# Per-batch split of threshold-tile generation between the vector and scalar engines, with a reordered first-batch prologue

A Trainium2 kernel in raw Bass, reviewed for correctness before it was run.

## The reference

~~~python
import numpy as np
import jax
import jax.numpy as jnp
def _softmax(x, axis=-1):
    return jax.nn.softmax(x, axis=axis)
def _gelu(x):
    return jax.nn.gelu(x, approximate=True)
def _silu(x):
    return jax.nn.silu(x)
def _sigmoid(x):
    return jax.nn.sigmoid(x)
def _layernorm(x, axis=-1, eps=1e-05):
    m = jnp.mean(x, axis=axis, keepdims=True)
    v = jnp.var(x, axis=axis, keepdims=True)
    return (x - m) / jnp.sqrt(v + eps)
def _scatter_add(tgt, idx, src, axis=0):
    return tgt.at[idx].add(src)
def _segment_sum(src, seg, n):
    return jax.ops.segment_sum(src, seg, n)
kernel_name = 'mk_adj_preln_d1_adj_r2_5d5061'
def setup_inputs(seed: int=0):
    np.random.seed(seed)
    _w = jnp.asarray
    def _rec_inputs():
        import jax
        import jax.numpy as jnp
        _gk = jax.random.key(seed)
        x = -0.0005207 + 1.001 * jax.random.normal(jax.random.fold_in(_gk, 1), (8, 1024, 128), jnp.float32)
        _a = jax.random.bernoulli(jax.random.fold_in(_gk, 2), 0.00195312, (8, 1024, 1024))
        _a = jnp.logical_or(_a, jnp.swapaxes(_a, -1, -2))
        _a = jnp.logical_or(_a, jnp.eye(1024, dtype=bool))
        adj = _a.astype(jnp.int32)
        return (x, adj)
    x, adj = _rec_inputs()
    def _L0_gnn_setup():
        import jax, jax.numpy as jnp
        import numpy as np
        B, N, IN_F, OUT_F, H, NUM_EDGE_TYPES = (16, 256, 128, 128, 8, 50)
        HEAD_DIM = OUT_F // H
        LN_EPS = 1e-05
        key = jax.random.key(seed)
        ks = jax.random.split(key, 8)
        x = jax.random.normal(ks[0], (B, N, IN_F), dtype=jnp.float32)
        adj = jax.random.randint(ks[1], (B, N, N), 0, 2, dtype=jnp.int32)
        edge_types = jax.random.randint(ks[2], (B, N, N), 0, NUM_EDGE_TYPES, dtype=jnp.int32)
        W = jax.random.normal(ks[3], (IN_F, OUT_F), dtype=jnp.float32) / np.sqrt(IN_F)
        a1 = jax.random.normal(ks[4], (HEAD_DIM,), dtype=jnp.float32) / np.sqrt(HEAD_DIM)
        a2 = jax.random.normal(ks[5], (HEAD_DIM,), dtype=jnp.float32) / np.sqrt(HEAD_DIM)
        edge_emb = jax.random.normal(ks[6], (NUM_EDGE_TYPES, H), dtype=jnp.float32) * 0.02
        edge_emb = edge_emb.at[0].set(0.0)
        ln_gamma = jnp.ones((OUT_F,), dtype=jnp.float32)
        ln_beta = jnp.zeros((OUT_F,), dtype=jnp.float32)
        return {'x': x, 'adj': adj, 'edge_types': edge_types, 'W': W, 'a1': a1, 'a2': a2, 'edge_emb': edge_emb, 'ln_gamma': ln_gamma, 'ln_beta': ln_beta}
    _L0_gnn_all = _L0_gnn_setup()
    _L0_gnn_in = {k: v for k, v in _L0_gnn_all.items() if k in ('W', 'a1', 'a2', 'edge_emb', 'ln_gamma', 'ln_beta')}
    del _L0_gnn_all
    return {'x': x, 'adj': adj, 'L0_gnn_W': _L0_gnn_in['W'], 'L0_gnn_a1': _L0_gnn_in['a1'], 'L0_gnn_a2': _L0_gnn_in['a2'], 'L0_gnn_edge_emb': _L0_gnn_in['edge_emb'], 'L0_gnn_ln_gamma': _L0_gnn_in['ln_gamma'], 'L0_gnn_ln_beta': _L0_gnn_in['ln_beta']}
def reference(x, adj, L0_gnn_W, L0_gnn_a1, L0_gnn_a2, L0_gnn_edge_emb, L0_gnn_ln_gamma, L0_gnn_ln_beta):
    import jax
    import jax.numpy as jnp
    def _L0_gnn_ref(x, adj, edge_types, W, a1, a2, edge_emb, ln_gamma, ln_beta):
        import jax, jax.numpy as jnp
        import numpy as np
        B, N, IN_F, OUT_F, H, NUM_EDGE_TYPES = (16, 256, 128, 128, 8, 50)
        HEAD_DIM = OUT_F // H
        LN_EPS = 1e-05
        Bx, Nx, _ = x.shape
        Wh = (x @ W).reshape(Bx, Nx, H, HEAD_DIM)
        s1 = jnp.einsum('bnhd,d->bnh', Wh, a1)
        s2 = jnp.einsum('bnhd,d->bnh', Wh, a2)
        e = s1[:, :, None, :] + s2[:, None, :, :] + edge_emb[edge_types]
        e = jnp.where(e > 0, e, 0.2 * e)
        e = jnp.where((adj == 0)[..., None], jnp.float32(-1000000000.0), e)
        alpha = jax.nn.softmax(e, axis=2)
        h = jnp.einsum('bijh,bjhd->bihd', alpha, Wh).reshape(Bx, Nx, OUT_F)
        mu = jnp.mean(h, axis=-1, keepdims=True)
        var = jnp.mean(jnp.square(h - mu), axis=-1, keepdims=True)
        hn = (h - mu) * jax.lax.rsqrt(var + LN_EPS) * ln_gamma + ln_beta
        return jax.nn.elu(hn)
    h = jnp.maximum(_layernorm(x, axis=-1), 0.0)
    x = x + _L0_gnn_ref(h, adj, adj, L0_gnn_W, L0_gnn_a1, L0_gnn_a2, L0_gnn_edge_emb, L0_gnn_ln_gamma, L0_gnn_ln_beta)
    return x
_drawn_inputs = setup_inputs
def setup_inputs(seed=0):
    import zlib
    import numpy as np
    out = dict(_drawn_inputs(seed))
    spreads = {'L0_gnn_ln_gamma': (1.0, 0.2), 'L0_gnn_ln_beta': (0.0, 0.1)}
    factors = {'L0_gnn_edge_emb': 32.15}
    for name, (base, spread) in spreads.items():
        noise = np.random.default_rng([zlib.crc32(name.encode()), seed]).standard_normal(out[name].shape)
        drawn = base * np.exp(spread * noise) if base else spread * noise
        out[name] = jnp.asarray(drawn.astype(out[name].dtype))
    for name, factor in factors.items():
        out[name] = (out[name] * factor).astype(out[name].dtype)
    return out
~~~

## The kernel before

This version passed the check below.

~~~python
import numpy as np
import concourse.bass as bass
from concourse import mybir
from contextlib import ExitStack
F32 = mybir.dt.float32
BF16 = mybir.dt.bfloat16
FP8 = mybir.dt.float8e4
U32 = mybir.dt.uint32
U8 = mybir.dt.uint8
ALU = mybir.AluOpType
ACT = mybir.ActivationFunctionType
AX = mybir.AxisListType
def gat_block(nc, x, adj, W, a1, a2, edge_emb, gamma, beta, out):
    Bn, N, F = x.shape
    H = edge_emb.shape[1]
    DH = F // H
    P = 128
    T = N // P
    R = 4
    K = T // R
    V = DH + 1
    C = 2 * V
    PARTS = 3
    CP = PARTS * C
    PITCH = 128
    BANK = 512
    NG = 4
    SLOPE = 0.2
    EPS = 1e-5
    BIG = float(2 ** 60)
    RHO_CAP = 100.0
    DVE_UNITS = [1, 1, 1, 1, 0, 1, 0, 1]
    DVE_G = sum(DVE_UNITS)
    ACT_G = H * T - DVE_G
    s1_rows = nc.dram_tensor("s1_rows", (2, H, N), F32, kind="Internal").ap()
    ctx = ExitStack()
    with ctx:
        def sb(name, shape, dt):
            return ctx.enter_context(nc.sbuf_tensor(name, shape, dt))
        def pb(name, shape, dt):
            return ctx.enter_context(nc.psum_tensor(name, shape, dt))
        def sem(name):
            return ctx.enter_context(nc.semaphore(name))
        ident = sb("ident", [P, P], F32)
        ones = sb("ones", [2 * H, P], F32)
        minus_half = sb("minus_half", [P, T], F32)
        w_sb = sb("w_sb", [P, F], F32)
        a12 = sb("a12", [P, 2, DH], F32)
        wa_prod = sb("wa_prod", [P, 2, F], F32)
        w_s = sb("w_s", [P, 2 * H], F32)
        edge = sb("edge", [P, H], F32)
        gam = sb("gam", [P, F], F32)
        bet = sb("bet", [P, F], F32)
        x_ln = sb("x_ln", [P, T, F], F32)
        x_res = sb("x_res", [P, T, F], F32)
        stats = sb("stats", [P, T, 6], F32)
        mv = sb("mv", [P, T, 2], F32)
        var = sb("var", [P, T], F32)
        rs = sb("rs", [P, T], F32)
        xn = sb("xn", [P, T, F], F32)
        hT = sb("hT", [P, N], F32)
        hsum = sb("hsum", [P, 1], F32)
        hsum_rep = sb("hsum_rep", [P, P], F32)
        sn = sb("sn", [P, T, 2 * H], F32)
        thr = [sb(f"thr{p}", [P, T, H], F32) for p in range(2)]
        bigs2 = [sb(f"bigs2{p}", [P, T, H], F32) for p in range(2)]
        wsum = [sb(f"wsum{p}", [P, H, V], F32) for p in range(2)]
        sT = sb("sT", [H, N], F32)
        smax = sb("smax", [2 * H, 1], F32)
        smax_diag = sb("smax_diag", [2 * H, H], F32)
        m_bc = sb("m_bc", [P, H], F32)
        expo = sb("expo", [P, 3, T, H], F32)
        bd = sb("bd", [P, 2, T, H], F32)
        rho = [sb(f"rho{p}", [P, T, H], F32) for p in range(2)]
        s1bc = sb("s1bc", [P, H, N], F32)
        xp = [sb(f"xp{p}", [P, T, H, PARTS, C], F32) for p in range(2)]
        adj8 = sb("adj8", [P, T, N], U8)
        mask = [sb(f"mask{p}", [P, K, N], U32) for p in range(2)]
        g = sb("g", [P, NG, K, N], U32)
        sumg = [sb(f"sumg{p}", [P, T, H, C], F32) for p in range(2)]
        summ = [sb(f"summ{p}", [P, T, H * V], F32) for p in range(2)]
        lone = sb("lone", [P, T], F32)
        num = sb("num", [P, T * H, V], F32)
        rden = sb("rden", [P, T * H], F32)
        agg = sb("agg", [P, T, F], F32)
        stats2 = sb("stats2", [P, T, 6], F32)
        mv2 = sb("mv2", [P, T, 2], F32)
        var2 = sb("var2", [P, T], F32)
        rs2 = sb("rs2", [P, T], F32)
        e_out = sb("e_out", [P, T, F], F32)
        acc = [pb(f"acc{q}", [P, T, PITCH], F32) for q in range(2)]
        mps = pb("mps", [P, 2, BANK], F32)
        fps = pb("fps", [P, 2 * BANK], F32)
        mps_flat = mps[:, :, :].rearrange("p a c -> p (a c)")
        g8 = g[:, :, :, :].bitcast(FP8).rearrange("p n k (i r) -> p n k i r", r=R)
        mask8 = [m[:, :, :].bitcast(FP8).rearrange("p k (i r) -> p k i r", r=R) for m in mask]
        xp16 = [q[:, :, :, :, :].bitcast(BF16).rearrange("p t h a (c w) -> p t h a c w", w=2)[:, :, :, :, :, 1]
                for q in xp]
        adj_w = adj8[:, :, :].bitcast(F32)
        const_ld = sem("const_ld")
        x_ln_ld = sem("x_ln_ld")
        x_res_ld = sem("x_res_ld")
        adj_ld = sem("adj_ld")
        s1_st = sem("s1_st")
        s1bc_ld = [sem(f"s1bc_ld{q}") for q in range(H // 2)]
        out_st = sem("out_st")
        ident_zero = sem("ident_zero")
        consts = sem("consts")
        waits_met = sem("waits_met")
        ws_prod = sem("ws_prod")
        ws_done = sem("ws_done")
        ln_stats = sem("ln_stats")
        ln_mv = sem("ln_mv")
        ln_var = sem("ln_var")
        ln_rs = sem("ln_rs")
        ln_done = sem("ln_done")
        hT_ps = sem("hT_ps")
        hT_done = sem("hT_done")
        hrep_done = sem("hrep_done")
        s_ps = sem("s_ps")
        sT_ps = sem("sT_ps")
        s_kept = sem("s_kept")
        thr_done = sem("thr_done")
        wsum_done = sem("wsum_done")
        sT_done = sem("sT_done")
        smax_done = sem("smax_done")
        diag_done = sem("diag_done")
        m_ps = sem("m_ps")
        m_done = sem("m_done")
        expo_step = sem("expo_step")
        exp_done = sem("exp_done")
        wh_ps = sem("wh_ps")
        values_done = sem("values_done")
        rest1 = sem("rest1")
        xp_done = sem("xp_done")
        mask_ps = sem("mask_ps")
        mask_done = sem("mask_done")
        gen_act = sem("gen_act")
        gen_dve = sem("gen_dve")
        g_done = sem("g_done")
        acc_done = sem("acc_done")
        sumg_done = sem("sumg_done")
        mterm_ps = sem("mterm_ps")
        summ_done = sem("summ_done")
        p_sub = sem("p_sub")
        p_lone = sem("p_lone")
        p_rho = sem("p_rho")
        p_add = sem("p_add")
        p_fix = sem("p_fix")
        p_rden = sem("p_rden")
        p_agg = sem("p_agg")
        p_stats = sem("p_stats")
        p_mv = sem("p_mv")
        p_var = sem("p_var")
        p_rs = sem("p_rs")
        p_gam = sem("p_gam")
        p_z = sem("p_z")
        p_exp = sem("p_exp")
        p_y = sem("p_y")
        p_out = sem("p_out")
        def nodes(ap2d):
            return ap2d.rearrange("(k p r) f -> p k r f", k=K, p=P)
        def tiles(t):
            return t.rearrange("p (k r) f -> p k r f", k=K)
        def graph(ap, b):
            return ap[b, :, :] if isinstance(b, int) else ap[bass.ds(b, 1), :, :].rearrange("a n f -> (a n) f")
        block = ctx.enter_context(nc.Block())
        def settle(eng):
            eng.sem_inc(waits_met, 1)
        def is_zero(n):
            return isinstance(n, int) and n == 0
        def each_batch(eng, batch):
            batch(0, 0, True, False)
            with eng.Fori(0, Bn // 2 - 1) as i:
                batch(i * 2 + 1, 1, True, True)
                batch(i * 2 + 2, 0, True, True)
            batch(Bn - 1, 1, False, True)
        @block.sync
        def _(sp):
            sp.dma_start(x_ln[:, :, :].rearrange("p (k r) f -> p k r f", k=K), nodes(x[0, :, :])).then_inc(x_ln_ld, 16)
            sp.dma_start(w_sb[:, :], W).then_inc(const_ld, 16)
            for c, v in enumerate((a1, a2)):
                sp.dma_start(a12[:, c, :], v.rearrange("(a d) -> a d", a=1).broadcast_to([P, DH])).then_inc(const_ld, 16)
            sp.dma_start(edge[:, :], edge_emb[1:2, :].broadcast_to([P, H])).then_inc(const_ld, 16)
            for t_, v in ((gam, gamma), (bet, beta)):
                sp.dma_start(t_[:, :], v.rearrange("(a d) -> a d", a=1).broadcast_to([P, F])).then_inc(const_ld, 16)
            def scores_out(n, p):
                sp.wait_ge(sT_done, n + 1)
                sp.dma_start(s1_rows[p, :, :], sT[:, :]).then_inc(s1_st, 16)
                sp.wait_ge(s1_st, (n + 1) * 16)
                for q in range(H // 2):
                    if not is_zero(n):
                        sp.wait_ge(gen_act, (n - 1) * ACT_G + ACT_G - sum(T - u for u in DVE_UNITS[2 * q + 2:]))
                        settle(sp)
                        sp.wait_ge(gen_dve, (n - 1) * DVE_G + sum(DVE_UNITS[:2 * q + 2]))
                        settle(sp)
                    sp.dma_start(s1bc[:, 2 * q:2 * q + 2, :],
                                 s1_rows[p:p + 1, 2 * q:2 * q + 2, :].broadcast_to([P, 2, N])).then_inc(s1bc_ld[q], 16)
            def load_x_ln(n):
                sp.wait_ge(ln_done, n)
                sp.dma_start(tiles(x_ln[:, :, :]), nodes(graph(x, n))).then_inc(x_ln_ld, 16)
            def store_out(n):
                sp.wait_ge(p_out, n + 1)
                sp.dma_start(nodes(graph(out, n)), tiles(x_res[:, :, :])).then_inc(out_st, 16)
            def load_x_res(n):
                if not is_zero(n):
                    sp.wait_ge(out_st, n * 16)
                sp.dma_start(tiles(x_res[:, :, :]), nodes(graph(x, n))).then_inc(x_res_ld, 16)
            scores_out(0, 0)
            def batch(b, p, front, post):
                if front:
                    load_x_ln(b + 1)
                    scores_out(b + 1, 1 - p)
                if post:
                    store_out(b - 1)
                load_x_res(b)
            each_batch(sp, batch)
            store_out(Bn - 1)
            sp.wait_ge(out_st, Bn * 16)
        @block.gpsimd
        def _(pool):
            pool.memset(ident[:, :], 0.0).then_inc(ident_zero, 1)
            pool.memset(ones[:, :], 1.0).then_inc(consts, 1)
            pool.memset(minus_half[:, :], -0.5).then_inc(consts, 1)
            pool.wait_ge(ident_zero, 1)
            pool.affine_select(out=ident[:, :], in_=ident[:, :], compare_op=ALU.not_equal, fill=1.0, base=0,
                               pattern=[[-1, P]], channel_multiplier=1).then_inc(consts, 1)
            for w in wsum:
                pool.memset(w[:, :, DH:V], float(N)).then_inc(consts, 1)
            def load_adj(n):
                pool.dma_start(tiles(adj8[:, :, :]), nodes(graph(adj, n))).then_inc(adj_ld, 16)
            def inverse_roots(n, var_done, var_, rs_, done):
                pool.wait_ge(var_done, n + 1)
                pool.tensor_tensor(rs_[:, :], var_[:, :], minus_half[:, :], ALU.pow).then_inc(done, 1)
            load_adj(0)
            pool.wait_ge(consts, 5)
            inverse_roots(0, ln_var, var, rs, ln_rs)
            def batch(b, p, front, post):
                if front:
                    pool.wait_ge(mask_ps, (b + 1) * K)
                    load_adj(b + 1)
                if front:
                    inverse_roots(b + 1, ln_var, var, rs, ln_rs)
                if post:
                    inverse_roots(b - 1, p_var, var2, rs2, p_rs)
            each_batch(pool, batch)
            inverse_roots(Bn - 1, p_var, var2, rs2, p_rs)
        @block.tensor
        def _(pe):
            pe.wait_ge(consts, 5)
            def mask_transpose(n, k):
                if k:
                    pe.wait_ge(mask_done, n * K + k)
                else:
                    pe.wait_ge(adj_ld, (n + 1) * 16)
                    if not is_zero(n):
                        pe.wait_ge(summ_done, n * (T // 2))
                for t in range(T):
                    last = nc.tensor.transpose(mps_flat[:, t * P:(t + 1) * P], adj_w[:, t, k * P:(k + 1) * P], ident[:, :])
                last.then_inc(mask_ps, 1)
            def h_transpose(n):
                pe.wait_ge(ln_done, n + 1)
                if not is_zero(n):
                    pe.wait_ge(values_done, n * 4)
                for t in range(T):
                    last = nc.tensor.transpose(fps[:, t * P:(t + 1) * P], xn[:, t, :], ident[:, :])
                last.then_inc(hT_ps, 1)
            def scores(n):
                pe.wait_ge(hT_done, n + 1)
                if is_zero(n):
                    pe.wait_ge(ws_done, 2)
                for t in range(T):
                    nc.tensor.matmul(fps[:, t * 2 * H:(t + 1) * 2 * H], hT[:, t * P:(t + 1) * P], w_s[:, :],
                                     start=True, stop=True)
                pe.wait_ge(hrep_done, n + 1)
                nc.tensor.matmul(fps[:, P:2 * P], hsum_rep[:, :], w_sb[:, :], start=True, stop=True).then_inc(s_ps, 1)
            def scores_by_row(n):
                pe.wait_ge(s_kept, (n + 1) * 2)
                pe.wait_ge(wsum_done, n + 1)
                for t in range(T):
                    last = nc.tensor.transpose(fps[0:2 * H, t * P:(t + 1) * P], sn[:, t, :], ident[:, :])
                last.then_inc(sT_ps, 1)
            def largest(n):
                pe.wait_ge(diag_done, n + 1)
                nc.tensor.matmul(fps[:, 0:H], ones[:, :], smax_diag[:, :], start=True, stop=True).then_inc(m_ps, 1)
            def node_values(n):
                pe.wait_ge(m_done, n + 1)
                for t in range(T):
                    last = nc.tensor.matmul(fps[:, t * F:(t + 1) * F], hT[:, t * P:(t + 1) * P], w_sb[:, :],
                                            start=True, stop=True)
                last.then_inc(wh_ps, 1)
            def head(b, p, h):
                n = b * H + h
                pe.wait_ge(g_done, n + 1)
                if h >= 2 or not is_zero(b):
                    pe.wait_ge(sumg_done, n - 1)
                settle(pe)
                for t in range(T):
                    for j in range(T):
                        last = nc.tensor.matmul(acc[h % 2][:, t, 0:CP].rearrange("p (a c) -> p a c", a=PARTS),
                                                g8[:, h % NG, j // R, t * P:(t + 1) * P, j % R],
                                                xp16[p][:, j, h, :, :],
                                                start=(j == 0), stop=(j == T - 1))
                last.then_inc(acc_done, 1)
            def mterm(b, p, q):
                if q:
                    pe.wait_ge(summ_done, b * (T // 2) + q)
                else:
                    pe.wait_ge(mask_done, (b + 1) * K)
                settle(pe)
                for c in range(2):
                    t = 2 * q + c
                    for j in range(T):
                        last = nc.tensor.matmul(mps[:, c, 0:PARTS * H * V],
                                                mask8[p][:, j // R, t * P:(t + 1) * P, j % R],
                                                xp16[p][:, j, :, :, V:C].rearrange("p h a c -> p a h c"),
                                                start=(j == 0), stop=(j == T - 1))
                last.then_inc(mterm_ps, 1)
            h_transpose(0)
            scores(0)
            scores_by_row(0)
            largest(0)
            node_values(0)
            for k in range(K):
                mask_transpose(0, k)
            def batch(b, p, front, post):
                pe.wait_ge(xp_done, b + 1)
                for h in range(H):
                    head(b, p, h)
                    if front:
                        if h == 0:
                            h_transpose(b + 1)
                        elif h == 1:
                            scores(b + 1)
                        elif h == 2:
                            scores_by_row(b + 1)
                        elif h == 4:
                            largest(b + 1)
                            mask_transpose(b + 1, 0)
                        elif h == 5:
                            node_values(b + 1)
                        elif h == 6:
                            mask_transpose(b + 1, 1)
                    if h < T // 2:
                        mterm(b, p, h)
            each_batch(pe, batch)
        @block.scalar
        def _(act):
            def gen(b, p, h, between=None):
                n = b * H + h
                first = isinstance(b, int) and b == 0
                act.wait_ge(s1bc_ld[h // 2], (b + 1) * 16)
                if h == 0:
                    act.wait_ge(thr_done, (b + 1) * 2)
                if not (first and h < NG):
                    act.wait_ge(acc_done, n - NG + 1)
                settle(act)
                for j in range(DVE_UNITS[h], T):
                    if between and j == T // 2:
                        between()
                        settle(act)
                    nc.scalar.activation(g8[:, h % NG, j // R, :, j % R], s1bc[:, h, :], ACT.Relu,
                                         bias=bigs2[p][:, j, h:h + 1], scale=BIG, saturate=False).then_inc(gen_act, 1)
            def h_out(n):
                act.wait_ge(hT_ps, n + 1)
                nc.scalar.activation(hT[:, :], fps[:, :], ACT.Relu, accum_out=hsum[:, :]).then_inc(hT_done, 1)
            def h_rep(n):
                act.wait_ge(hT_done, n + 1)
                nc.scalar.activation(hsum_rep[:, :], hsum[:, :].broadcast_to([P, P]), ACT.Copy).then_inc(hrep_done, 1)
            def rows_out(n):
                act.wait_ge(sT_ps, n + 1)
                if not is_zero(n):
                    act.wait_ge(s1_st, n * 16)
                nc.scalar.activation(sT[:, :], fps[0:H, :], ACT.Copy).then_inc(sT_done, 1)
            def exps(n, p):
                act.wait_ge(expo_step, (n + 1) * 4)
                nc.scalar.activation(bd[:, :, :, :], expo[:, 0:2, :, :], ACT.Exp).then_inc(exp_done, 1)
                nc.scalar.activation(rho[p][:, :, :], expo[:, 2, :, :], ACT.Exp).then_inc(exp_done, 1)
            def out_exp(n):
                act.wait_ge(p_z, (n + 1) * T)
                nc.scalar.activation(e_out[:, :, :], agg[:, :, :], ACT.Exp, bias=1.0).then_inc(p_exp, 1)
            h_out(0)
            h_rep(0)
            rows_out(0)
            exps(0, 0)
            gen(0, 0, 0)
            gen(0, 0, 1)
            def batch(b, p, front, post):
                for h in range(H):
                    step = None
                    if front and h == 1:
                        step = lambda: (h_out(b + 1), h_rep(b + 1))
                    if front and h == 3:
                        step = lambda: rows_out(b + 1)
                    if post and h == 4:
                        step = lambda: out_exp(b - 1)
                    if front and h == 5:
                        exps(b + 1, 1 - p)
                    if h < H - 2:
                        gen(b, p, h + 2, step)
                    elif front:
                        gen(b + 1, 1 - p, h + 2 - H, step)
            each_batch(act, batch)
            out_exp(Bn - 1)
        @block.vector
        def _(dve):
            v = nc.vector
            def gen(b, p, h):
                n = b * H + h
                first = isinstance(b, int) and b == 0
                dve.wait_ge(s1bc_ld[h // 2], (b + 1) * 16)
                if not (first and h < NG):
                    dve.wait_ge(acc_done, n - NG + 1)
                settle(dve)
                for j in range(DVE_UNITS[h]):
                    v.tensor_scalar(g8[:, h % NG, j // R, :, j % R], s1bc[:, h, :], thr[p][:, j, h:h + 1], None,
                                    ALU.is_gt, saturate=False).then_inc(gen_dve, 1)
            def mask_g(b, p, h):
                dve.wait_ge(gen_act, b * ACT_G + sum(T - u for u in DVE_UNITS[:h + 1]))
                dve.wait_ge(gen_dve, b * DVE_G + sum(DVE_UNITS[:h + 1]))
                if h == 0:
                    dve.wait_ge(mask_done, (b + 1) * K)
                v.tensor_tensor(g[:, h % NG, :, :], g[:, h % NG, :, :], mask[p][:, :, :], ALU.bitwise_and).then_inc(g_done, 1)
            def sum_parts(b, p, h):
                dve.wait_ge(acc_done, b * H + h + 1)
                v.tensor_reduce(sumg[p][:, :, h, :], acc[h % 2][:, :, 0:CP].rearrange("p t (a c) -> p t c a", a=PARTS),
                                axis=AX.X, op=ALU.add).then_inc(sumg_done, 1)
            def sum_mterm(b, p, q):
                dve.wait_ge(mterm_ps, b * (T // 2) + q + 1)
                v.tensor_reduce(summ[p][:, 2 * q:2 * q + 2, :],
                                mps[:, :, 0:PARTS * H * V].rearrange("p t (a c) -> p t c a", a=PARTS),
                                axis=AX.X, op=ALU.add).then_inc(summ_done, 1)
            def mask_out(n, p, k):
                dve.wait_ge(mask_ps, n * K + k + 1)
                v.tensor_scalar(mask[p][:, k, :], mps_flat.bitcast(U32), 3, None,
                                ALU.logical_shift_left).then_inc(mask_done, 1)
            def ln_in(n):
                dve.wait_ge(x_ln_ld, (n + 1) * 16)
                for t in range(T):
                    v.bn_stats(stats[:, t, :], x_ln[:, t, :]).then_inc(ln_stats, 1)
                dve.wait_ge(ln_stats, (n + 1) * T)
                settle(dve)
                for t in range(T):
                    v.bn_aggr(mv[:, t, :], stats[:, t, :]).then_inc(ln_mv, 1)
                dve.wait_ge(ln_mv, (n + 1) * T)
                v.tensor_scalar(var[:, :], mv[:, :, 1], EPS, None, ALU.add).then_inc(ln_var, 1)
            def ln_out(n):
                dve.wait_ge(ln_rs, n + 1)
                if not is_zero(n):
                    dve.wait_ge(hT_ps, n)
                for t in range(T):
                    last = v.tensor_scalar(xn[:, t, :], x_ln[:, t, :], mv[:, t, 0:1], rs[:, t:t + 1],
                                           ALU.subtract, ALU.mult)
                last.then_inc(ln_done, 1)
            def keep_scores(n, p):
                dve.wait_ge(s_ps, n + 1)
                if not (isinstance(n, int) and n < 2):
                    dve.wait_ge(p_fix, (n - 1) * T)
                s = fps[:, 0:2 * H * T].rearrange("p (t c) -> p t c", t=T)
                v.tensor_tensor(sn[:, :, H:2 * H], s[:, :, H:2 * H],
                                edge[:, :].rearrange("p (a h) -> p a h", a=1).broadcast_to([P, T, H]), ALU.add).then_inc(s_kept, 1)
                v.tensor_copy(sn[:, :, 0:H], s[:, :, 0:H]).then_inc(s_kept, 1)
                v.tensor_copy(wsum[p][:, :, 0:DH], fps[:, P:2 * P].rearrange("p (h c) -> p h c", h=H)).then_inc(wsum_done, 1)
                dve.wait_ge(s_kept, (n + 1) * 2)
                v.tensor_scalar(thr[p][:, :, :], sn[:, :, H:2 * H], -1.0, None, ALU.mult).then_inc(thr_done, 1)
                v.tensor_scalar(bigs2[p][:, :, :], sn[:, :, H:2 * H], BIG, None, ALU.mult).then_inc(thr_done, 1)
            def row_max(n):
                dve.wait_ge(sT_done, n + 1)
                v.reduce_max(smax[:, :], fps[0:2 * H, :], axis=AX.X).then_inc(smax_done, 1)
                dve.wait_ge(smax_done, n + 1)
                v.tensor_scalar(smax_diag[:, :], ident[0:2 * H, H:2 * H], smax[:, 0:1], None, ALU.mult).then_inc(diag_done, 1)
            def exponents(n):
                dve.wait_ge(m_ps, n + 1)
                v.tensor_copy(m_bc[:, :], fps[:, 0:H]).then_inc(m_done, 1)
                dve.wait_ge(m_done, n + 1)
                m = m_bc[:, :].rearrange("p (a h) -> p a h", a=1).broadcast_to([P, T, H])
                if not is_zero(n):
                    dve.wait_ge(exp_done, n * 2)
                v.tensor_tensor(expo[:, 0, :, :], sn[:, :, H:2 * H], m, ALU.subtract).then_inc(expo_step, 1)
                v.tensor_tensor(expo[:, 2, :, :], sn[:, :, 0:H], m, ALU.add).then_inc(expo_step, 1)
                dve.wait_ge(expo_step, n * 4 + 2)
                v.tensor_scalar(expo[:, 1, :, :], expo[:, 0, :, :], SLOPE, None, ALU.mult).then_inc(expo_step, 1)
                v.tensor_scalar(expo[:, 2, :, :], expo[:, 2, :, :], RHO_CAP, 1.0 - SLOPE, ALU.min, ALU.mult).then_inc(expo_step, 1)
            def values(n, p):
                dve.wait_ge(wh_ps, n + 1)
                dve.wait_ge(exp_done, n * 2 + 2)
                wh = fps[:, :].rearrange("p (q c) -> p q c", c=DH)
                q = xp[p][:, :, :, 0, :].rearrange("p t h c -> p (t h) c")
                for c in range(2):
                    f = bd[:, c, :, :].rearrange("p t (h a) -> p (t h) a", a=1)
                    v.tensor_tensor(q[:, :, c * V:c * V + DH], wh, f.broadcast_to([P, T * H, DH]), ALU.mult).then_inc(values_done, 1)
                    v.tensor_copy(q[:, :, c * V + DH:(c + 1) * V], f).then_inc(values_done, 1)
            def split(n, p):
                w = [xp[p][:, :, :, a, :].rearrange("p t h c -> p (t h) c") for a in range(PARTS)]
                up = [xp16[p][:, :, :, a, :].rearrange("p t h c -> p (t h) c") for a in range(PARTS)]
                dve.wait_ge(values_done, (n + 1) * 4)
                v.tensor_tensor(w[1], w[0], up[0], ALU.subtract).then_inc(rest1, 1)
                dve.wait_ge(rest1, n + 1)
                v.tensor_tensor(w[2], w[1], up[1], ALU.subtract).then_inc(xp_done, 1)
            def combine(n, p):
                dve.wait_ge(sumg_done, (n + 1) * H)
                dve.wait_ge(summ_done, (n + 1) * (T // 2))
                sg = sumg[p][:, :, :, :].rearrange("p t h c -> p (t h) c")
                sm = summ[p][:, :, :].rearrange("p t (h c) -> p (t h) c", c=V)
                r = rho[p][:, :, :].rearrange("p t (h a) -> p (t h) a", a=1).broadcast_to([P, T * H, V])
                v.tensor_scalar(lone[:, :], summ[p][:, :, DH], 0.0, None, ALU.is_equal).then_inc(p_lone, 1)
                v.tensor_tensor(num[:, :, :], sg[:, :, 0:V], r, ALU.mult).then_inc(p_rho, 1)
                dve.wait_ge(p_lone, n + 1)
                v.tensor_tensor(sm, sm, sg[:, :, V:C], ALU.subtract).then_inc(p_sub, 1)
                dve.wait_ge(p_rho, n + 1)
                dve.wait_ge(p_sub, n + 1)
                v.tensor_tensor(num[:, :, :], num[:, :, :], sm, ALU.add).then_inc(p_add, 1)
            def mend(n, p):
                dve.wait_ge(p_add, n + 1)
                dve.wait_ge(wsum_done, n + 1)
                nt = num[:, :, :].rearrange("p (t h) c -> p t (h c)", t=T)
                for t in range(T):
                    v.scalar_tensor_tensor(nt[:, t, :], wsum[p][:, :, :].rearrange("p h c -> p (h c)"), lone[:, t:t + 1],
                                           nt[:, t, :], ALU.mult, ALU.add).then_inc(p_fix, 1)
            def normalise(n):
                dve.wait_ge(p_fix, (n + 1) * T)
                v.reciprocal(rden[:, :], num[:, :, DH]).then_inc(p_rden, 1)
                dve.wait_ge(p_rden, n + 1)
                v.tensor_tensor(agg[:, :, :].rearrange("p t (h c) -> p (t h) c", c=DH), num[:, :, 0:DH],
                                rden[:, :].rearrange("p (q a) -> p q a", a=1).broadcast_to([P, T * H, DH]),
                                ALU.mult).then_inc(p_agg, 1)
            def out_stats(n):
                dve.wait_ge(p_agg, n + 1)
                for t in range(T):
                    v.bn_stats(stats2[:, t, :], agg[:, t, :]).then_inc(p_stats, 1)
                dve.wait_ge(p_stats, (n + 1) * T)
                settle(dve)
                for t in range(T):
                    v.bn_aggr(mv2[:, t, :], stats2[:, t, :]).then_inc(p_mv, 1)
                dve.wait_ge(p_mv, (n + 1) * T)
                v.tensor_scalar(var2[:, :], mv2[:, :, 1], EPS, None, ALU.add).then_inc(p_var, 1)
            def out_norm(n):
                for t in range(T):
                    v.scalar_tensor_tensor(agg[:, t, :], agg[:, t, :], mv2[:, t, 0:1], gam[:, :], ALU.subtract,
                                           ALU.mult).then_inc(p_gam, 1)
            def out_beta(n):
                dve.wait_ge(p_rs, n + 1)
                dve.wait_ge(p_gam, (n + 1) * T)
                for t in range(T):
                    v.scalar_tensor_tensor(agg[:, t, :], agg[:, t, :], rs2[:, t:t + 1], bet[:, :], ALU.mult,
                                           ALU.add).then_inc(p_z, 1)
            def out_elu(n):
                dve.wait_ge(p_z, (n + 1) * T)
                dve.wait_ge(x_res_ld, (n + 1) * 16)
                v.scalar_tensor_tensor(x_res[:, :, :], agg[:, :, :], -1.0, x_res[:, :, :], ALU.max, ALU.add).then_inc(p_y, 1)
                dve.wait_ge(p_y, n + 1)
                dve.wait_ge(p_exp, n + 1)
                v.scalar_tensor_tensor(x_res[:, :, :], e_out[:, :, :], 1.0, x_res[:, :, :], ALU.min, ALU.add).then_inc(p_out, 1)
            dve.wait_ge(const_ld, 6 * 16)
            for c in range(2):
                v.tensor_tensor(wa_prod[:, c, :].rearrange("p (h d) -> p h d", h=H),
                                w_sb[:, :].rearrange("p (h d) -> p h d", h=H),
                                a12[:, c:c + 1, :].broadcast_to([P, H, DH]), ALU.mult).then_inc(ws_prod, 1)
            dve.wait_ge(ws_prod, 2)
            v.tensor_reduce(w_s[:, :], wa_prod[:, :, :].rearrange("p c (h d) -> p (c h) d", h=H), axis=AX.X,
                            op=ALU.add).then_inc(ws_done, 1)
            v.tensor_scalar(bet[:, :], bet[:, :], -1.0, None, ALU.add).then_inc(ws_done, 1)
            dve.wait_ge(ws_done, 2)
            ln_in(0)
            ln_out(0)
            keep_scores(0, 0)
            row_max(0)
            exponents(0)
            gen(0, 0, 0)
            values(0, 0)
            split(0, 0)
            for k in range(K):
                mask_out(0, 0, k)
            def batch(b, p, front, post):
                for h in range(H):
                    if h < H - 1:
                        gen(b, p, h + 1)
                    mask_g(b, p, h)
                    if front:
                        if h == 0:
                            ln_in(b + 1)
                        if h == 2:
                            keep_scores(b + 1, 1 - p)
                        if h == 5:
                            exponents(b + 1)
                    if h:
                        sum_parts(b, p, h - 1)
                    if 0 < h <= T // 2:
                        sum_mterm(b, p, h - 1)
                    if front:
                        if h == 4:
                            row_max(b + 1)
                        if h == 5:
                            mask_out(b + 1, 1 - p, 0)
                        if h == 6:
                            values(b + 1, 1 - p)
                        if h == 7:
                            mask_out(b + 1, 1 - p, 1)
                            split(b + 1, 1 - p)
                            gen(b + 1, 1 - p, 0)
                    if post:
                        if h == 0:
                            combine(b - 1, 1 - p)
                    if front and h == 0:
                        ln_out(b + 1)
                    if post:
                        if h == 0:
                            mend(b - 1, 1 - p)
                        if h == 1:
                            normalise(b - 1)
                        if h == 2:
                            out_stats(b - 1)
                            out_norm(b - 1)
                        if h == 3:
                            out_beta(b - 1)
                        if h == 6:
                            out_elu(b - 1)
                sum_parts(b, p, H - 1)
            each_batch(dve, batch)
            combine(Bn - 1, 1)
            mend(Bn - 1, 1)
            normalise(Bn - 1)
            out_stats(Bn - 1)
            out_norm(Bn - 1)
            out_beta(Bn - 1)
            out_elu(Bn - 1)
_INS = ['x', 'adj', 'L0_gnn_W', 'L0_gnn_a1', 'L0_gnn_a2', 'L0_gnn_edge_emb', 'L0_gnn_ln_gamma', 'L0_gnn_ln_beta']
def kernel(**inputs):
    import concourse.bacc as _bacc
    from concourse.bass_utils import run_bass_kernel_spmd as _run
    nc = _bacc.Bacc("TRN2", target_bir_lowering=False, num_devices=1)
    arrays, args = {}, []
    for name in _INS:
        a = np.ascontiguousarray(inputs[name])
        arrays[f"in_{name}_dram"] = a
        args.append(nc.dram_tensor(f"in_{name}_dram", a.shape, mybir.dt.from_np(a.dtype), kind="ExternalInput").ap())
    o = nc.dram_tensor("out_0_dram", inputs['x'].shape, F32, kind="ExternalOutput").ap()
    gat_block(nc, *args, o)
    r = _run(nc, [arrays], core_ids=[0])
    return r.results[0]["out_0_dram"]
~~~

## The change

The change balances `gen` between the vector and scalar engines separately for the first, middle and last batches, because the engines are loaded differently at the two ends of the pipeline. A helper `count` turns the three tables into cumulative targets for `gen_act` and `gen_dve`, including inside the runtime loop. The prologue is also reordered. Layer-norm statistics start before the constants land, the two mask transposes fill gaps in the tensor engine's score chain, and the vector engine's first `gen` moves behind `split`.

~~~diff
--- before.py
+++ after.py
@@ -28,11 +28,20 @@
     SLOPE = 0.2
     EPS = 1e-5
     BIG = float(2 ** 60)
     RHO_CAP = 100.0
-    DVE_UNITS = [1, 1, 1, 1, 0, 1, 0, 1]
-    DVE_G = sum(DVE_UNITS)
-    ACT_G = H * T - DVE_G
+    FIRST = [3, 1, 2, 2, 2, 2, 1, 1]
+    MID = [1, 1, 1, 1, 0, 1, 0, 1]
+    LAST = [1, 1, 2, 2, 2, 2, 2, 2]
+    assert LAST[:2] == MID[:2]
+    def dve_tiles(b):
+        return (FIRST if b == 0 else LAST if b == Bn - 1 else MID) if isinstance(b, int) else MID
+    def act_tiles(b):
+        return [T - u for u in dve_tiles(b)]
+    def count(tiles, b, h):
+        if isinstance(b, int) and b == 0:
+            return sum(tiles(0)[:h + 1])
+        return sum(tiles(0)) + (b - 1) * sum(tiles(1)) + sum(tiles(b)[:h + 1])
     s1_rows = nc.dram_tensor("s1_rows", (2, H, N), F32, kind="Internal").ap()
     ctx = ExitStack()
     with ctx:
         def sb(name, shape, dt):
@@ -189,11 +198,11 @@
                 sp.dma_start(s1_rows[p, :, :], sT[:, :]).then_inc(s1_st, 16)
                 sp.wait_ge(s1_st, (n + 1) * 16)
                 for q in range(H // 2):
                     if not is_zero(n):
-                        sp.wait_ge(gen_act, (n - 1) * ACT_G + ACT_G - sum(T - u for u in DVE_UNITS[2 * q + 2:]))
+                        sp.wait_ge(gen_act, count(act_tiles, n - 1, 2 * q + 1))
                         settle(sp)
-                        sp.wait_ge(gen_dve, (n - 1) * DVE_G + sum(DVE_UNITS[:2 * q + 2]))
+                        sp.wait_ge(gen_dve, count(dve_tiles, n - 1, 2 * q + 1))
                         settle(sp)
                     sp.dma_start(s1bc[:, 2 * q:2 * q + 2, :],
                                  s1_rows[p:p + 1, 2 * q:2 * q + 2, :].broadcast_to([P, 2, N])).then_inc(s1bc_ld[q], 16)
             def load_x_ln(n):
@@ -316,14 +325,14 @@
                                                 xp16[p][:, j, :, :, V:C].rearrange("p h a c -> p a h c"),
                                                 start=(j == 0), stop=(j == T - 1))
                 last.then_inc(mterm_ps, 1)
             h_transpose(0)
+            mask_transpose(0, 0)
             scores(0)
             scores_by_row(0)
+            mask_transpose(0, 1)
             largest(0)
             node_values(0)
-            for k in range(K):
-                mask_transpose(0, k)
             def batch(b, p, front, post):
                 pe.wait_ge(xp_done, b + 1)
                 for h in range(H):
                     head(b, p, h)
@@ -354,9 +363,9 @@
                     act.wait_ge(thr_done, (b + 1) * 2)
                 if not (first and h < NG):
                     act.wait_ge(acc_done, n - NG + 1)
                 settle(act)
-                for j in range(DVE_UNITS[h], T):
+                for j in range(dve_tiles(b)[h], T):
                     if between and j == T // 2:
                         between()
                         settle(act)
                     nc.scalar.activation(g8[:, h % NG, j // R, :, j % R], s1bc[:, h, :], ACT.Relu,
@@ -411,14 +420,14 @@
                 dve.wait_ge(s1bc_ld[h // 2], (b + 1) * 16)
                 if not (first and h < NG):
                     dve.wait_ge(acc_done, n - NG + 1)
                 settle(dve)
-                for j in range(DVE_UNITS[h]):
+                for j in range(dve_tiles(b)[h]):
                     v.tensor_scalar(g8[:, h % NG, j // R, :, j % R], s1bc[:, h, :], thr[p][:, j, h:h + 1], None,
                                     ALU.is_gt, saturate=False).then_inc(gen_dve, 1)
             def mask_g(b, p, h):
-                dve.wait_ge(gen_act, b * ACT_G + sum(T - u for u in DVE_UNITS[:h + 1]))
-                dve.wait_ge(gen_dve, b * DVE_G + sum(DVE_UNITS[:h + 1]))
+                dve.wait_ge(gen_act, count(act_tiles, b, h))
+                dve.wait_ge(gen_dve, count(dve_tiles, b, h))
                 if h == 0:
                     dve.wait_ge(mask_done, (b + 1) * K)
                 v.tensor_tensor(g[:, h % NG, :, :], g[:, h % NG, :, :], mask[p][:, :, :], ALU.bitwise_and).then_inc(g_done, 1)
             def sum_parts(b, p, h):
@@ -550,8 +559,9 @@
                 v.scalar_tensor_tensor(x_res[:, :, :], agg[:, :, :], -1.0, x_res[:, :, :], ALU.max, ALU.add).then_inc(p_y, 1)
                 dve.wait_ge(p_y, n + 1)
                 dve.wait_ge(p_exp, n + 1)
                 v.scalar_tensor_tensor(x_res[:, :, :], e_out[:, :, :], 1.0, x_res[:, :, :], ALU.min, ALU.add).then_inc(p_out, 1)
+            ln_in(0)
             dve.wait_ge(const_ld, 6 * 16)
             for c in range(2):
                 v.tensor_tensor(wa_prod[:, c, :].rearrange("p (h d) -> p h d", h=H),
                                 w_sb[:, :].rearrange("p (h d) -> p h d", h=H),
@@ -559,19 +569,17 @@
             dve.wait_ge(ws_prod, 2)
             v.tensor_reduce(w_s[:, :], wa_prod[:, :, :].rearrange("p c (h d) -> p (c h) d", h=H), axis=AX.X,
                             op=ALU.add).then_inc(ws_done, 1)
             v.tensor_scalar(bet[:, :], bet[:, :], -1.0, None, ALU.add).then_inc(ws_done, 1)
-            dve.wait_ge(ws_done, 2)
-            ln_in(0)
             ln_out(0)
+            mask_out(0, 0, 0)
             keep_scores(0, 0)
+            mask_out(0, 0, 1)
             row_max(0)
             exponents(0)
-            gen(0, 0, 0)
             values(0, 0)
             split(0, 0)
-            for k in range(K):
-                mask_out(0, 0, k)
+            gen(0, 0, 0)
             def batch(b, p, front, post):
                 for h in range(H):
                     if h < H - 1:
                         gen(b, p, h + 1)
~~~

## The check

The check is the build for the chip, then a run in the instruction-level simulator with its race detector on. The run must end, and the outputs must be finite and agree with the reference within bounds. The ways it can end:

A. it passes
B. a data race: two accesses to the same memory (SBUF, PSUM or DRAM) that nothing orders, a PSUM bank conflict among them
C. a semaphore race: a wait that different increments can meet, or an increment or clear that is not ordered with a wait and can change what the wait sees
D. deadlock or hang: instructions wait on each other for ever, whether the build finds the cycle, the simulator stops, or the run times out
E. NaN or inf turns up in an output or on the way
F. wrong values: finite, but they differ from the reference by more than the check allows
G. a read of memory that was never written or still holds another tile's data, or an access out of bounds
H. the build refuses the kernel: no space, an operand or instruction that the hardware rules do not allow, or a check of the builder such as low-precision accumulation
I. the chip stops the program with an error

## The review, before the run

**Semaphore totals (highest risk).** The vector engine's tables sum to FIRST 14, MID 6 and LAST 14. With T=8 and H=8 the scalar engine therefore does 50, 58 and 50.
- Over eight batches `gen_dve` ends at 14+6·6+14 = 64 and `gen_act` at 50+6·58+50 = 448. Together that is 512 = 8·8·8, so each tile is generated once.
- `count` for b≥1 gives `sum(tiles(0)) + (b - 1) * sum(tiles(1))` plus a prefix. `tiles(1)` is MID, so b=7 starts from 50+348 and 14+36, which matches.
- b=0 takes its own branch.
- `scores_out(1)` calls `count` with integer 0 and gets the FIRST prefix. Inside the loop `n - 1` runs from 1 to 6, always MID.
- Each of the two semaphores has one incrementing engine working in program order.

**Loop seam.** The last loop trip is symbolic b=6 and prefetches batch 7 with MID: heads 0 and 1 on the scalar engine, head 0 on the vector engine. Batch 7 then continues with LAST. This agrees only because `assert LAST[:2] == MID[:2]` holds ([1,1]). Batch 0 prefetches batch 1 as an integer and also gets MID.

**`between` hook.** It fires at `j == T // 2`, which is 4. The largest starting j is 3, so `h_out`, `rows_out` and `out_exp` are never skipped.

**g slots.** The vector engine now writes up to three byte lanes per head.
- Lanes `range(u)` and `range(u, T)` are disjoint bytes, as they were before.
- Slot reuse still waits for `acc_done`, and `mask_g` waits for both counters before its in-place AND.
- FP8 at byte offsets 1 and 2 is legal: the Trainium skill's "SBUF — State Buffer" page lets a one-byte dtype start anywhere.

**s1bc reload.** It waits for both engines' prefixes through head 2q+1, so every reader of that pair is done.

**thr.** The vector engine never waits for `thr_done`. `row_max`'s `smax_done` wait follows a later instruction on the same in-order engine, and the first `gen` now sits even later.

**Prologue deadlock check.**
- Tensor order: h_transpose, mask 0, scores, scores_by_row, mask 1, largest, node_values.
- Vector order: ln_out, mask_out 0, keep_scores, mask_out 1, row_max, exponents, values, split, gen.
- Mask 0 needs only `adj_ld`, which gpsimd issues before any wait of its own that depends on another engine.
- Mask 1 needs `mask_done`≥1, which comes from mask_out 0.
- mask_out 1 needs `mask_ps`≥2. The tensor engine reaches that after `s_kept`≥2 and `wsum_done`≥1, both set by the preceding `keep_scores`.
- `largest` needs `diag_done`, which comes after mask_out 1. No cycle.

**PSUM banks.** Mask transposes write `mps` while the scalar and vector engines read `fps`; these are separate banks. Mask 1 overwrites `mps` only after mask_out 0's completion. `mterm` waits for `mask_done`≥2. The `fps` handoffs are unchanged.

**adj8 reload.** It still waits for `mask_ps`≥2, so both transposes have read it.

**Dropped `ws_done` wait on the vector engine.** `w_s` is read only by the tensor engine, which keeps `pe.wait_ge(ws_done, 2)`. `bet` is next read in `out_beta`. The vector engine's `s_ps` wait already follows that tensor wait, so the write is ordered.

**Early `ln_in(0)`.** It needs only `x_ln_ld`. `ln_out` waits for `ln_rs`, and gpsimd has `minus_half` through `consts`≥5.

**Numerics.** `s1 > -s2` and `Relu(BIG*s1 + BIG*s2)` agree in sign, and both set the exponent bit that the 0x08 mask keeps. Both paths were already in use, so only the proportion changes.

**Uninitialised reads.** The transposes fill all 1024 columns of `mps` before each mask_out.

**Least trust.** `count` with symbolic b: it puts an integer on the left of a loop expression, a form the old code did not use, so it relies on the builder accepting reversed addition. The arithmetic itself is right.

Chances: A 88%, B 3%, C 2%, D 2%, E 0.5%, F 1%, G 0.5%, H 2.5%, I 0.5%.

Forecast: A.

## The result

The version passed the check.

## Which parts matter

Each of these was run through the same check:

- the change without its part at lines 554 to 573 (from `dve.wait_ge(const_ld, 6 * 16)`) of the kernel before: deadlocked ("DeadlockException: Deadlock detected! / simulate(): machine quiescent with 47 timeline(s) still parked — deadlock: /   core 0 I-254: parked on SemWait { wait: SyncWait { sync_type: semaphore, id: 139, ant_name: Some("mask_ps"), wait_mode: sem_ge_imm, wait_value: Some(2), wait_reg: None }, receive_overhead_ns: 8 }")

## Why

**Vector and tensor order in the prologue.** This is the only place that a run with a part left out decides. The new tensor-engine order is `h_transpose(0)`, `mask_transpose(0, 0)`, `scores(0)`, `scores_by_row(0)`, `mask_transpose(0, 1)`, `largest(0)`, `node_values(0)`. The second mask transpose begins with `pe.wait_ge(mask_done, n * K + k)`, here 0·2+1 = 1. The vector engine must therefore finish one `mask_out` before the tensor engine can reach `largest(0)`.

The new vector order supplies this: `ln_out(0)`, `mask_out(0, 0, 0)`, `keep_scores(0, 0)`, `mask_out(0, 0, 1)`, `row_max(0)`, `exponents(0)`.
- `mask_out(0, 0, 0)` waits for `mask_ps` 1, which the tensor engine posts before `scores(0)`.
- `mask_out(0, 0, 1)` waits for `mask_ps` 2. The tensor engine posts that after `scores_by_row(0)`, whose own waits are for `s_kept` 2 and `wsum_done` 1. Both come from `keep_scores`, earlier on the vector engine.

With the old vector prologue and the new tensor order, both mask_outs stand after `exponents(0)` in vector code order. `exponents(0)` waits for `m_ps` 1, which `largest(0)` posts, and `largest(0)` stands after `mask_transpose(0, 1)` in tensor code order. So the tensor engine holds at `mask_done` 1 while the vector engine holds at `m_ps` 1. The run deadlocked. The printed line shows a timeline parked on `mask_ps` 2. By code order that is gpsimd's `pool.wait_ge(mask_ps, (b + 1) * K)` in the first batch, because the vector engine cannot get as far as its own wait for 2. It is a victim of the cycle, not a member.

Putting `mask_out(0, 0, 1)` before `keep_scores` would close another cycle, through `s_kept` (not run). So would the old tensor order with the new vector order: `mask_out(0, 0, 0)` would precede `keep_scores`, while `mask_transpose(0, 0)` would follow `scores_by_row` (not run).

**mps.** The second transpose overwrites `mps` only after the first `mask_out` has incremented `mask_done`. The first `mterm` of batch 0 waits for `mask_done` 2.

**Cumulative targets.** The vector engine makes 14, 6 and 14 tiles in the first, a middle and the last batch, and the scalar engine 50, 58 and 50. Over eight batches that is 64 and 448, or 512 in all. `count` gives batch 7 the bases 14+36 = 50 and 50+348 = 398, which are the increments of batches 0 to 6.

**The seam at batch 7.** The loop's third and last trip runs batches 5 and 6. Batch 6 prefetches from batch 7 with a symbolic index, hence with MID: heads 0 and 1 on the scalar engine, head 0 on the vector engine. `LAST[:2] == MID[:2]` makes these the tiles that `count` later expects. With `LAST[0]` at 2 and no assert, `gen_act` would run one over, so that `mask_g` could pass before a scalar tile is written, and `gen_dve` would end one short of the target for the last head, so that a run that got that far would wait there for ever (not run).

**Dropped wait.** The write of `bet` is ordered before `out_beta` through `pe.wait_ge(ws_done, 2)` and the later `s_ps` wait on the vector engine. `w_s` is read by the tensor engine only, behind the same wait.

**What is not settled.** No run isolates the tables, `count` or the tensor-engine reorder. The pass covers them only together. Nothing shown says whether the change is faster.

## On a chip

Two engines write different bytes of the same 32-bit words of `g` with no order between them, and the new tables move that boundary to lanes 2 and 3 for some heads. The skill's SBUF page allows a one-byte operand to start at any address, but nothing shown says how the chip handles such neighbouring byte writes when they coincide. The gain in time is also left open.

## The review in hindsight

The forecast was right. The deciding step was the prologue check, which wrote out both engine orders and followed the waits that tie the mask steps to the score chain: "`largest` needs `diag_done`, which comes after mask_out 1. No cycle." The run without the vector-engine part shows how much rested on that step, since the new tensor order deadlocks against the old vector prologue.

The review treated the new pair of orders as one finished schedule. It did not say that the two reorders depend on each other, and it put its least trust in `count` with an integer on the left of a loop expression. The builder took that form. The interleaving of the two engines is the one place that a run shows to be fragile, and the review had closed it correctly.

## What to carry to other kernels

When work is moved earlier on one in-order engine and it needs a handshake with another, write both engines' orders side by side and check that each wait's increment stands early enough on the other side. A reorder that is sound with its partner can deadlock without it, as the run here shows. In a deadlock report, find the cycle from code order first: a parked wait that is printed may belong to an engine that is only downstream of it.
